# A change to a kernel

A Trainium2 kernel in raw Bass. Each change is traced through the code before it is run; then its result is given, and at the end why.

## The inputs

From the reference program:

~~~python
kernel_name = 'mk_adj_ffn_d1_adj_r2_aa1d55'
~~~

The reference program's inputs, by name, type and shape:

~~~text
x: float32 [64, 128, 128]
adj: float32 [128, 128]
L0_gnn_W1: float32 [128, 256]
L0_gnn_W2: float32 [256, 512]
L0_gnn_W3: float32 [512, 128]
L0_ffn_router_w: float32 [8, 128]
L0_ffn_w1: float32 [8, 128, 128]
L0_ffn_b1: float32 [8, 128]
L0_ffn_w2: float32 [8, 128, 128]
L0_ffn_b2: float32 [8, 128]
~~~

## The kernel

This version passes the check below. Parts that the changes do not touch are left out, as marked.

~~~python
import concourse.bass as bass
from concourse import mybir
from concourse.alu_op_type import AluOpType as ALU
from contextlib import ExitStack
def gnn_moe_kernel(
    nc: bass.Bass,
    x: bass.AP,
    adj_t: bass.AP,
    gnn_w1: bass.AP,
    gnn_w2: bass.AP,
    gnn_w3: bass.AP,
    router_t: bass.AP,
    ffn_w1: bass.AP,
    ffn_b1_t: bass.AP,
    ffn_w2: bass.AP,
    ffn_b2: bass.AP,
    out: bass.AP,
):
    f32 = mybir.dt.float32
    f32r = mybir.dt.float32r
    u32 = mybir.dt.uint32
    ACT = mybir.ActivationFunctionType
    AX = mybir.AxisListType.X
    GROUPS, P, GF = x.shape
    F = gnn_w1.shape[0]
    B = GF // F
    T = B * P
# ... lines 28 to 31 left out
    E = ffn_w1.shape[1]
    TOP = 2
    BANK = 512
    BN = 6
    EPS = 1e-5
    GUARD = 1e-12
    DONE = 16
    GATED_BUFS = 4
    POOL_LOWS = (4, 5)
    PARTS = 4
    LOOP_FROM, LOOP_TO = 4, GROUPS - 2
    ctx = ExitStack()
    with ctx:
        def sb(name, shape, dt=f32):
            return ctx.enter_context(nc.sbuf_tensor(name, shape, dt))
        def pb(name):
            return ctx.enter_context(nc.psum_tensor(name, [P, BANK], f32))
        def sem(name):
            return ctx.enter_context(nc.semaphore(name))
# ... lines 51 to 66 left out
        up_hi = sb("up_hi", [P, E, P], f32r)
        up_lo = sb("up_lo", [P, E, P], f32r)
# ... lines 69 to 74 left out
        b2_parts = sb("b2_parts", [PARTS * E, F], f32r)
# ... lines 76 to 91 left out
        x1 = sb("x1", [P, B, F])
        xhat2 = sb("xhat2", [P, B, F])
# ... lines 94 to 97 left out
        base = [sb(f"base{i}", [P, B, F]) for i in range(2)]
        xt = sb("xt", [P, T])
        xt_hi = [sb(f"xt_hi{i}", [P, T], f32r) for i in range(2)]
        xt_lo = [sb(f"xt_lo{i}", [P, T], f32r) for i in range(2)]
# ... lines 102 to 116 left out
        ct_sb = sb("ct_sb", [E, T])
        ct_parts = sb("ct_parts", [PARTS * E, T], f32r)
        gate = [sb(f"gate{i}", [P, E, T]) for i in range(2)]
        hid = [sb(f"hid{i}", [P, T]) for i in range(E)]
        gated = [sb(f"gated{i}", [P, T]) for i in range(GATED_BUFS)]
# ... lines 122 to 124 left out
        out_sb = [sb(f"out_sb{i}", [P, B, F]) for i in range(2)]
        ct_dram = nc.dram_tensor("ct_dram", [GROUPS, E, T], f32, kind="Internal").ap()
        chain_ps = pb("chain_ps")
        pair_ps = [pb(f"pair_ps{i}") for i in range(2)]
        turn_ps = pb("turn_ps")
        route_ps = pb("route_ps")
        hid_ps = [pb(f"hid_ps{i}") for i in range(2)]
        yt_ps = pb("yt_ps")
        early_ps = yt_ps
        graph_loaded = sem("graph_loaded")
        w1_loaded = sem("w1_loaded")
        w2_loaded = sem("w2_loaded")
        w3_loaded = sem("w3_loaded")
        router_loaded = sem("router_loaded")
        b1_loaded = sem("b1_loaded")
        b2_loaded = sem("b2_loaded")
        up_loaded = sem("up_loaded")
        down_loaded = sem("down_loaded")
        x_loaded = [sem(f"x_loaded{i}") for i in range(2)]
        ct_stored = sem("ct_stored")
        gate_loaded = [[sem(f"gate_loaded{i}{half}") for half in range(2)] for i in range(2)]
        out_stored = [sem(f"out_stored{i}") for i in range(2)]
        ident_zero = sem("ident_zero")
        consts_ready = sem("consts_ready")
        ids_int = sem("ids_int")
        a_ready = sem("a_ready")
        w1_split_hi = sem("w1_split_hi")
# ... lines 152 to 183 left out
        xhat2_done = sem("xhat2_done")
        base_done = sem("base_done")
# ... lines 186 to 189 left out
        logits_product = sem("logits_product")
        softmax_link = sem("softmax_link")
        shifted_done = sem("shifted_done")
        exps_done = sem("exps_done")
        combine_done = sem("combine_done")
        ct_product = sem("ct_product")
        ct_ready = sem("ct_ready")
        hid_product = sem("hid_product")
        hid_ready = sem("hid_ready")
        gated_ready = sem("gated_ready")
        gated_hi_ready = sem("gated_hi_ready")
        gated_lo_ready = sem("gated_lo_ready")
        gated_lo_pool_ready = sem("gated_lo_pool_ready")
# ... lines 203 to 206 left out
        out_ready = sem("out_ready")
        SOFTMAX_LINKS = 13
        def run_steps(eng, step):
            everything = dict(graph=True, next_group=True, load_ahead=True, select=True, experts=True)
            step(0, 0, **{**everything, "select": False, "experts": False})
            step(1, 1, **{**everything, "experts": False})
            step(2, 0, **everything)
            step(3, 1, **everything)
            with eng.Fori(LOOP_FROM // 2, LOOP_TO // 2, 1) as pair:
                for parity in range(2):
                    step(pair * 2 + parity, parity, **everything)
            step(LOOP_TO, 0, **{**everything, "load_ahead": False})
            step(LOOP_TO + 1, 1, **{**everything, "load_ahead": False, "next_group": False})
            step(GROUPS, 0, graph=False, next_group=False, load_ahead=False, select=True, experts=True)
            step(GROUPS + 1, 1, graph=False, next_group=False, load_ahead=False, select=False, experts=True)
        def lows_before(m, e):
            return m * (E - len(POOL_LOWS)) + sum(i not in POOL_LOWS for i in range(e + 1))
        def turns_late(s):
            return isinstance(s, int) and s < 3
        def ah_ahead(s):
            return isinstance(s, int) and 0 < s < 3
        def landed(group, parity, dmas=1):
            return (group - parity) * (DONE * dmas // 2) + DONE * dmas
        block = ctx.enter_context(nc.Block())
        @block.sync
        def _(sp):
            sp.dma_start(x_sb[0][:], x[0].rearrange("p (b f) -> p b f", b=B)).then_inc(x_loaded[0], DONE)
            sp.dma_start(adj_sb[:], adj_t).then_inc(graph_loaded, DONE)
            sp.dma_start(w1_raw[:], gnn_w1).then_inc(w1_loaded, DONE)
            sp.dma_start(w2_raw[:], gnn_w2.rearrange("(c p) h -> p c h", p=P)).then_inc(w2_loaded, DONE)
            sp.dma_start(x_sb[1][:], x[1].rearrange("p (b f) -> p b f", b=B)).then_inc(x_loaded[1], DONE)
            sp.dma_start(w3g[:], gnn_w3.rearrange("(c p) f -> p c f", p=P)).then_inc(w3_loaded, DONE)
            sp.dma_start(router[:], router_t).then_inc(router_loaded, DONE)
            sp.dma_start(b1_sb[:], ffn_b1_t).then_inc(b1_loaded, DONE)
            sp.wait_ge(b2_zero, 1)
            for part in range(1, PARTS):
                sp.dma_start(b2_raw[part * E:(part + 1) * E, :], ffn_b2).then_inc(b2_loaded, DONE)
            sp.dma_start(up_raw[:], ffn_w1).then_inc(up_loaded, DONE)
            sp.dma_start(down_raw[:], ffn_w2).then_inc(down_loaded, DONE)
            sp.wait_ge(b2_split, 1)
            last_rows = slice((PARTS - 1) * E, PARTS * E)
            sp.dma_start(b2_parts[last_rows, :].bitcast(f32), b2_lo[last_rows, :].bitcast(f32)).then_inc(b2_stacked, DONE)
            def step(s, parity, graph, next_group, load_ahead, select, experts):
                c, m = s - 1, s - 2
                if load_ahead:
                    x_from = x[bass.ds(s + 2, 1)].rearrange("o p (b f) -> (o p) b f", b=B)
                    sp.wait_ge(x1_done, s + 1)
                    sp.dma_start(x_sb[parity][:], x_from).then_inc(x_loaded[parity], DONE)
                if select:
                    ct_to = ct_dram[bass.ds(c, 1)].rearrange("o e t -> (o e) t")
                    gate_from = (ct_dram[bass.ds(c, 1)].rearrange("o e t -> o (e t)").partition_broadcast(P)
                                 .rearrange("p o (h e t) -> p (o h) e t", h=2, e=E // 2))
                    if not (isinstance(s, int) and s < 3):
                        sp.wait_ge(yt_ready, c - 1)
                    sp.wait_ge(ct_ready, c + 1)
                    sp.dma_start(ct_to, ct_sb[:]).then_inc(ct_stored, DONE)
                    sp.wait_ge(ct_stored, (c + 1) * DONE)
                    for half in range(2):
                        sp.dma_start(gate[1 - parity][:, half * E // 2:(half + 1) * E // 2, :],
                                     gate_from[:, half, :, :]).then_inc(gate_loaded[1 - parity][half], DONE)
                if experts:
                    out_to = out[bass.ds(m, 1)].rearrange("o p (b f) -> (o p) b f", b=B)
                    sp.wait_ge(out_ready, m + 1)
                    sp.dma_start(out_to, out_sb[parity][:]).then_inc(out_stored[parity], DONE)
            run_steps(sp, step)
            for parity in range(2):
                sp.wait_ge(out_stored[parity], GROUPS // 2 * DONE)
        @block.gpsimd
        def _(pool):
            nc.gpsimd.memset(b2_raw[:], 0.0).then_inc(b2_zero, 1)
            nc.gpsimd.memset(ident[:], 0.0).then_inc(ident_zero, 1)
            nc.gpsimd.memset(neg_half[:], -0.5)
            nc.gpsimd.memset(neg_one[:], -1.0)
            nc.gpsimd.memset(eps[:], EPS)
            nc.gpsimd.memset(euler[:], 2.718281828459045)
            nc.gpsimd.iota(best_at[:, 0, 0:E], pattern=[[1, E]], base=0, channel_multiplier=0).then_inc(ids_int, 1)
            pool.wait_ge(ids_int, 1)
            nc.gpsimd.tensor_copy(expert_id[:], best_at[:, 0, 0:E])
            pool.wait_ge(ident_zero, 1)
            nc.gpsimd.affine_select(out=ident[:], in_=ident[:], compare_op=ALU.not_equal, fill=1.0, base=0,
                                    pattern=[[-1, P]], channel_multiplier=1).then_inc(consts_ready, 1)
            def root(group, moments_done, moments, var, var_done, rstd, rstd_done):
                pool.wait_ge(moments_done, group + 1)
                nc.gpsimd.tensor_tensor(var[:], moments[:, :, 1], eps[:], ALU.add).then_inc(var_done, 1)
                pool.wait_ge(var_done, group + 1)
                nc.gpsimd.tensor_tensor(rstd[:], var[:], neg_half[:], ALU.pow).then_inc(rstd_done, 1)
            def first_scales(group):
                root(group, moments1_done, moments1, var1, var1_done, rstd1, rstd1_done)
                pool.wait_ge(rstd1_done, group + 1)
                nc.gpsimd.tensor_tensor(neg_mean[:], moments1[:, :, 0], neg_one[:], ALU.mult).then_inc(neg_mean_done, 1)
                pool.wait_ge(neg_mean_done, group)
                nc.gpsimd.tensor_tensor(offset1[:], neg_mean[:], rstd1[:], ALU.mult).then_inc(offset1_done, 1)
            def step(s, parity, graph, next_group, load_ahead, select, experts):
                if select:
                    pool.wait_ge(shifted_done, s)
                    nc.gpsimd.tensor_tensor(exps[:].rearrange("p b e -> p (b e)"), euler[:],
                                            shifted[:].rearrange("p b e -> p (b e)"), ALU.pow).then_inc(exps_done, 1)
                if experts and (graph or select):
                    for e in POOL_LOWS:
                        pool.wait_ge(gated_hi_ready, (s - 2) * E + e + 1)
                        nc.gpsimd.tensor_tensor(gated_lo[e][:], gated[e % GATED_BUFS][:], gated_hi[e][:].bitcast(f32),
                                                ALU.subtract).then_inc(gated_lo_pool_ready, 1)
                if graph:
                    root(s, moments2_done, moments2, var2, var2_done, rstd2, rstd2_done)
                    if load_ahead:
                        first_scales(s + 2)
                    pool.wait_ge(xhat2_done, s + 1)
                    if experts:
                        pool.wait_ge(out_ready, s - 1)
                    nc.gpsimd.tensor_tensor(base[parity][:], x1[:], xhat2[:], ALU.add).then_inc(base_done, 1)
            pool.wait_ge(consts_ready, 1)
            root(0, moments1_done, moments1, var1, var1_done, rstd1, rstd1_done)
            first_scales(1)
            run_steps(pool, step)
        @block.vector
        def _(dve):
            def norm_moments(v, stats, moments, moments_done):
                for b in range(B):
                    nc.vector.bn_stats(stats[:, b, :], v[:, b, :])
                dve.drain()
                for b in range(B):
                    last = nc.vector.bn_aggr(moments[:, b, :], stats[:, b, :])
                last.then_inc(moments_done, 1)
            def normalise(v, moments, rstd, rstd_done, xhat, xhat_done, group):
                dve.wait_ge(rstd_done, group + 1)
                for b in range(B):
                    last = nc.vector.tensor_scalar(xhat[:, b, :], v[:, b, :], moments[:, b, 0:1], rstd[:, b:b + 1],
                                                   ALU.subtract, ALU.mult)
                last.then_inc(xhat_done, 1)
            def first_moments(group, parity):
                dve.wait_ge(x_loaded[parity], landed(group, parity))
                norm_moments(x_sb[parity], stats1, moments1, moments1_done)
            def round_off(lo, value, hi, hi_ready, count, lo_ready):
                dve.wait_ge(hi_ready, count)
                nc.vector.tensor_tensor(lo, value, hi.bitcast(f32), ALU.subtract).then_inc(lo_ready, 1)
            def gate_expert(m, parity, e, final=False):
                dve.wait_ge(hid_ready, m * E + e + 1)
                if e % (E // 2) == 0:
                    dve.wait_ge(gate_loaded[parity][e // (E // 2)], landed(m, parity))
                if e >= GATED_BUFS and final:
                    dve.wait_ge(final_down, e - GATED_BUFS + 1)
                elif e >= GATED_BUFS:
                    dve.wait_ge(gated_lo_ready, lows_before(m, e - GATED_BUFS))
                nc.vector.tensor_tensor(gated[e % GATED_BUFS][:], hid[e][:], gate[parity][:, e, :],
                                        ALU.mult).then_inc(gated_ready, 1)
            def gate_low(m, e):
                round_off(gated_lo[e][:], gated[e % GATED_BUFS][:], gated_hi[e][:], gated_hi_ready, m * E + e + 1,
                          gated_lo_ready)
            def shift_logits(c):
                dve.wait_ge(logits_product, c + 1)
                logits = route_ps[:, 0:B * E].rearrange("p (b e) -> p b e", b=B)
                nc.vector.tensor_reduce(top_logit[:], logits, AX, ALU.max).then_inc(softmax_link, 1)
                dve.wait_ge(softmax_link, c * SOFTMAX_LINKS + 1)
                nc.vector.tensor_tensor(shifted[:], logits, top_logit[:].unsqueeze(2).to_broadcast([P, B, E]),
                                        ALU.subtract).then_inc(shifted_done, 1)
            def select_experts(c):
                links = [1]
                def link(instruction, alone=False):
                    links[0] += 1
                    instruction.then_inc(softmax_link, 1)
                    if alone:
                        dve.drain()
                        return
                    dve.wait_ge(softmax_link, c * SOFTMAX_LINKS + links[0])
                dve.wait_ge(exps_done, c + 1)
                link(nc.vector.tensor_reduce(exp_sum[:], exps[:], AX, ALU.add))
                link(nc.vector.reciprocal(exp_inv[:], exp_sum[:]))
                link(nc.vector.tensor_tensor(probs[:], exps[:], exp_inv[:].unsqueeze(2).to_broadcast([P, B, E]),
                                             ALU.mult), alone=True)
                for b in range(B):
                    last = nc.vector.max(best[:, b, :], probs[:, b, :])
                link(last, alone=True)
                for b in range(B):
                    last = nc.vector.max_index(best_at[:, b, :], best[:, b, :], probs[:, b, :])
                link(last)
                nc.vector.tensor_copy(best_id[:], best_at[:, :, 0:TOP])
                link(nc.vector.tensor_tensor(pair_sum[:], best[:, :, 0], best[:, :, 1], ALU.add))
                link(nc.vector.tensor_scalar(pair_inv[:], pair_sum[:], GUARD, None, ALU.max))
                link(nc.vector.reciprocal(pair_sum[:], pair_inv[:]))
                nc.vector.tensor_tensor(pair_w[:], best[:, :, 0:TOP], pair_sum[:].unsqueeze(2).to_broadcast([P, B, TOP]),
                                        ALU.mult)
                link(nc.vector.tensor_tensor(
                    chosen[:], expert_id[:].unsqueeze(1).unsqueeze(1).to_broadcast([P, B, TOP, E]),
                    best_id[:].unsqueeze(3).to_broadcast([P, B, TOP, E]), ALU.is_equal))
                link(nc.vector.tensor_tensor(weighed[:], chosen[:], pair_w[:].unsqueeze(3).to_broadcast([P, B, TOP, E]),
                                             ALU.mult))
                if not (isinstance(c, int) and c == 0):
                    dve.wait_ge(ct_product, c)
                link(nc.vector.tensor_tensor(combine[:, :, 0, :], weighed[:, :, 0, :], weighed[:, :, 1, :], ALU.add))
                for part in (1, 3):
                    last = nc.vector.tensor_copy(combine[:, :, part, :].bitcast(f32r), combine[:, :, 0, :])
                link(last)
                assert links[0] == SOFTMAX_LINKS
                nc.vector.tensor_tensor(combine[:, :, 2, :], combine[:, :, 0, :], combine[:, :, 1, :],
                                        ALU.subtract).then_inc(combine_done, 1)
            def head_low(group, bank):
                round_off(ax_lo[:], bank[:], ax_hi[:], ax_hi_ready, group + 1, ax_lo_ready)
            def ah_low(group):
                for k in range(C1):
                    round_off(ah_lo[:, k, :], pair_ps[k][:], ah_hi[:, k, :], ah_hi_ready, group * C1 + k + 1, ah_lo_ready)
            def turned_low(group, parity):
                round_off(xt_lo[parity][:], turn_ps[:], xt_hi[parity][:], xt_hi_ready, group + 1, xt_lo_ready)
            def second_norm(s):
                normalise(x1, moments2, rstd2, rstd2_done, xhat2, xhat2_done, s)
            def write_out(m, parity):
                dve.wait_ge(y_product, m + 1)
                dve.wait_ge(base_done, m + 1)
                if not (isinstance(m, int) and m < 2):
                    dve.wait_ge(out_stored[parity], (m - parity) * (DONE // 2))
                nc.vector.tensor_tensor(out_sb[parity][:].rearrange("p b f -> p (b f)"), turn_ps[:],
                                        base[parity][:].rearrange("p b f -> p (b f)"), ALU.add).then_inc(out_ready, 1)
            def step(s, parity, graph, next_group, load_ahead, select, experts):
                c, m = s - 1, s - 2
                if graph:
                    if not ah_ahead(s):
                        ah_low(s)
# ... lines 423 to 452 left out
                    if not experts:
                        ah_low(s + 1)
                    dve.wait_ge(as3_product, s + 1)
                    if not (isinstance(s, int) and s == 0):
                        dve.wait_ge(base_done, s)
                    nc.vector.tensor_tensor(x1[:].rearrange("p b f -> p (b f)"), chain_ps[:],
                                            x_sb[parity][:].rearrange("p b f -> p (b f)"), ALU.add).then_inc(x1_done, 1)
                    dve.wait_ge(x1_done, s + 1)
                    norm_moments(x1, stats2, moments2, moments2_done)
                    if experts:
# ... lines 463 to 470 left out
                    if next_group and experts:
                        second_norm(s)
                        if load_ahead:
                            first_moments(s + 2, parity)
                    elif not next_group:
                        turned_low(s, parity)
                elif select:
                    shift_logits(c)
                    gate_expert(m, parity, 0)
                    for e in range(1, 4):
                        gate_expert(m, parity, e)
                        gate_low(m, e - 1)
                    select_experts(c)
                    gate_low(m, 3)
                    for e in range(4, E):
                        gate_expert(m, parity, e)
                    gate_low(m, 6)
                    gate_low(m, 7)
                else:
                    for e in range(E):
                        gate_expert(m, parity, e, final=True)
                if experts:
                    write_out(m, parity)
            def split(raw, hi, lo, hi_done, lo_done):
                nc.vector.tensor_copy(hi[:], raw[:]).then_inc(hi_done, 1)
                round_off(lo[:], raw[:], hi[:], hi_done, 1, lo_done)
            dve.wait_ge(graph_loaded, DONE)
            nc.vector.tensor_tensor(a_t[:], adj_sb[:], adj_sb[:], ALU.mult).then_inc(a_ready, 1)
            first_moments(0, 0)
            dve.wait_ge(w1_loaded, DONE)
            split(w1_raw, w1_hi, w1_lo, w1_split_hi, w1_split)
            normalise(x_sb[0], moments1, rstd1, rstd1_done, xhat1, xhat1_done, 0)
            first_moments(1, 1)
            dve.wait_ge(w2_loaded, DONE)
            split(w2_raw, w2_hi, w2_lo, w2_split_hi, w2_split)
            dve.wait_ge(b2_loaded, (PARTS - 1) * DONE)
            split(b2_raw, b2_parts, b2_lo, b2_split_hi, b2_split)
            head_low(0, chain_ps)
            dve.wait_ge(up_loaded, DONE)
            nc.vector.tensor_copy(up_hi[:], up_raw[:])
            dve.wait_ge(down_loaded, DONE)
            nc.vector.tensor_copy(down_hi[:], down_raw[:]).then_inc(ffn_split_hi, 1)
            dve.wait_ge(ffn_split_hi, 1)
            nc.vector.tensor_tensor(up_lo[:], up_raw[:], up_hi[:].bitcast(f32), ALU.subtract)
            nc.vector.tensor_tensor(down_lo[:], down_raw[:], down_hi[:].bitcast(f32), ALU.subtract).then_inc(ffn_split, 1)
            head_low(1, early_ps)
            dve.wait_ge(consts_ready, 1)
            run_steps(dve, step)
        @block.scalar
        def _(act):
            def expert_hidden(m, e):
                act.wait_ge(hid_product, m * E + e + 1)
                nc.scalar.activation(hid[e][:], hid_ps[e % 2][:], ACT.Gelu,
                                     bias=b1_sb[:, e:e + 1]).then_inc(hid_ready, 1)
            def expert_high(m, e):
                act.wait_ge(gated_ready, m * E + e + 1)
                nc.scalar.activation(gated_hi[e][:], gated[e % GATED_BUFS][:], ACT.Copy).then_inc(gated_hi_ready, 1)
            def graph_head(group, bank):
                act.wait_ge(ax_product, group + 1)
                nc.scalar.activation(ax_hi[:], bank[:], ACT.Copy).then_inc(ax_hi_ready, 1)
            def graph_hidden1(group, k, banks):
                act.wait_ge(h1_product, group * 2 + k + 1)
                nc.scalar.activation(h1[:, 2 * k:2 * k + 2, :].rearrange("p b h -> p (b h)"), banks[k][:],
                                     ACT.Relu).then_inc(h1_ready, 1)
            def ah_high(group):
                for k in range(C1):
                    act.wait_ge(ah_product, group * C1 + k + 1)
                    nc.scalar.activation(ah_hi[:, k, :], pair_ps[k][:], ACT.Copy).then_inc(ah_hi_ready, 1)
            def turned_high(group, parity):
                act.wait_ge(xt_product, group + 1)
                nc.scalar.activation(xt[:], turn_ps[:], ACT.Copy).then_inc(xt_ready, 1)
                nc.scalar.activation(xt_hi[parity][:], turn_ps[:], ACT.Copy).then_inc(xt_hi_ready, 1)
            def first_norm(group, parity, half):
                act.wait_ge(offset1_done, group)
                for b in (2 * half, 2 * half + 1):
                    last = nc.scalar.activation(xhat1[:, b, :], x_sb[parity][:, b, :], ACT.Identity,
                                                bias=offset1[:, b:b + 1], scale=rstd1[:, b:b + 1])
                if half == 1:
                    last.then_inc(xhat1_done, 1)
            def combine_out(c):
                act.wait_ge(ct_product, c + 1)
                if not (isinstance(c, int) and c == 0):
                    act.wait_ge(ct_stored, c * DONE)
                nc.scalar.activation(ct_sb[:], route_ps[0:E, :], ACT.Copy)
                nc.scalar.activation(ct_parts[:], route_ps[0:PARTS * E, :], ACT.Copy).then_inc(ct_ready, 1)
            def step(s, parity, graph, next_group, load_ahead, select, experts):
                c, m = s - 1, s - 2
                if graph:
                    if not ah_ahead(s):
                        ah_high(s)
# ... lines 561 to 569 left out
                    for j in range(C2):
                        act.wait_ge(h2_product, s * C2 + j + 1)
                        nc.scalar.activation(h2_t[:, j, :], pair_ps[j % 2][:], ACT.Relu).then_inc(h2_ready, 1)
                        if j == 1 and select and not experts:
                            turned_high(c, 1 - parity)
# ... lines 575 to 592 left out
                    act.wait_ge(s3_product, s + 1)
                    nc.scalar.activation(s3[:].rearrange("p b f -> p (b f)"), chain_ps[:], ACT.Copy).then_inc(s3_ready, 1)
                    if not experts:
                        if select:
# ... lines 597 to 607 left out
                        expert_high(m, 6)
                    if experts:
                        expert_high(m, 7)
                    if not next_group:
                        turned_high(s, parity)
                elif select:
                    for e in range(5):
                        expert_hidden(m, e)
                    expert_high(m, 0)
                    expert_hidden(m, 5)
                    expert_high(m, 1)
                    expert_hidden(m, 6)
                    expert_high(m, 2)
                    expert_hidden(m, 7)
                    expert_high(m, 3)
                    expert_hidden(m + 1, 0)
                    expert_hidden(m + 1, 1)
                    combine_out(c)
                    for e in range(4, E):
                        expert_high(m, e)
                    for e in range(2, 6):
                        expert_hidden(m + 1, e)
                else:
                    for e in range(6, E):
                        expert_hidden(m, e)
                if experts and (graph or select):
                    act.wait_ge(down_done, m + 1)
                    nc.scalar.activation(yt_sb[:], yt_ps[:], ACT.Copy).then_inc(yt_ready, 1)
                if next_group and experts:
                    graph_hidden1(s + 1, 0, pair_ps)
                    graph_hidden1(s + 1, 1, pair_ps)
# ... lines 639 to 646 left out
        @block.tensor
        def _(pe):
            def three_passes(dst, w_hi, w_lo, v_hi, v_lo, start, stop):
                nc.tensor.matmul(dst, w_hi, v_hi, start=start, stop=False)
                nc.tensor.matmul(dst, w_hi, v_lo, start=False, stop=False)
                return nc.tensor.matmul(dst, w_lo, v_hi, start=False, stop=stop)
            def expert_up(m, parity, e, first_waits=False):
                if e == 0:
                    pe.wait_ge(xt_lo_ready, m + 1)
                if e >= 2 or first_waits:
                    pe.wait_ge(hid_ready, m * E + e - 1)
                three_passes(hid_ps[e % 2][:], up_hi[:, e, :], up_lo[:, e, :], xt_hi[parity][:], xt_lo[parity][:],
                             True, True).then_inc(hid_product, 1)
            def expert_down(m, e):
                if e in POOL_LOWS:
                    pe.wait_ge(gated_lo_pool_ready, m * len(POOL_LOWS) + POOL_LOWS.index(e) + 1)
                else:
                    pe.wait_ge(gated_lo_ready, lows_before(m, e))
                last = three_passes(yt_ps[:], down_hi[:, e, :], down_lo[:, e, :], gated_hi[e][:], gated_lo[e][:],
                                    False, e == E - 1)
                if e == E - 1:
                    last.then_inc(down_done, 1)
            def graph_ax(group, bank):
                pe.wait_ge(xhat1_done, group + 1)
                if not (isinstance(group, int) and group < 3):
                    pe.wait_ge(x1_done, group)
                for b in range(B):
                    last = nc.tensor.matmul(bank[:, b * P:(b + 1) * P], xhat1[:, b, :], a_t[:], start=True, stop=True)
                last.then_inc(ax_product, 1)
            def graph_hidden1(group, k, banks):
                if k == 0:
                    pe.wait_ge(ax_lo_ready, group + 1)
                for b in (2 * k, 2 * k + 1):
                    dst = banks[k][:, (b % 2) * H1:(b % 2 + 1) * H1]
                    hi, lo = ax_hi[:, b * P:(b + 1) * P], ax_lo[:, b * P:(b + 1) * P]
                    nc.tensor.matmul(dst, hi, w1_hi[:], start=True, stop=False)
                    nc.tensor.matmul(dst, hi, w1_lo[:], start=False, stop=False)
                    last = nc.tensor.matmul(dst, lo, w1_hi[:], start=False, stop=True)
                last.then_inc(h1_product, 1)
            def graph_ah(group):
                pe.wait_ge(h1_ready, group * 2 + 1)
                for k in range(C1):
                    for b in range(B):
                        if k == 0 and b == 2:
                            pe.wait_ge(h1_ready, group * 2 + 2)
                        last = nc.tensor.matmul(pair_ps[k][:, b * P:(b + 1) * P], h1[:, b, k * P:(k + 1) * P], a_t[:],
                                                start=True, stop=True)
                    last.then_inc(ah_product, 1)
            def graph_hidden2(s, j):
                if j == 0:
                    pe.wait_ge(ah_lo_ready, (s + 1) * C1)
                if j >= 2:
                    pe.wait_ge(h2_ready, s * C2 + j - 1)
                for k in range(C1):
                    last = three_passes(pair_ps[j % 2][:], w2_hi[:, k, j * P:(j + 1) * P], w2_lo[:, k, j * P:(j + 1) * P],
                                        ah_hi[:, k, :], ah_lo[:, k, :], k == 0, k == C1 - 1)
                last.then_inc(h2_product, 1)
            def graph_out(s, j):
                pe.wait_ge(h2_ready, s * C2 + j + 1)
                if j == 0 and ah_ahead(s):
                    pe.wait_ge(x1_done, s)
                for b in range(B):
                    last = nc.tensor.matmul(chain_ps[:, b * F:(b + 1) * F], h2_t[:, j, b * P:(b + 1) * P], w3g[:, j, :],
                                            start=(j == 0 and b == 0), stop=(j == C2 - 1), skip_group_check=True)
                return last
            def combine_across(c):
                pe.wait_ge(combine_done, c + 1)
                for b in range(B):
                    last = nc.tensor.transpose(route_ps[0:PARTS * E, b * P:(b + 1) * P],
                                               combine[:, b, :, :].rearrange("p k e -> p (k e)"), ident[:])
                last.then_inc(ct_product, 1)
            def turn(group):
                pe.wait_ge(xhat2_done, group + 1)
                for b in range(B):
                    last = nc.tensor.transpose(turn_ps[:, b * P:(b + 1) * P], xhat2[:, b, :], ident[:])
                last.then_inc(xt_product, 1)
            def route(group):
                pe.wait_ge(xt_ready, group + 1)
                if not (isinstance(group, int) and group == 0):
                    pe.wait_ge(ct_ready, group)
                for b in range(B):
                    last = nc.tensor.matmul(route_ps[:, b * E:(b + 1) * E], xt[:, b * P:(b + 1) * P], router[:],
                                            start=True, stop=True)
                last.then_inc(logits_product, 1)
            def expert_biases(m):
                pe.wait_ge(ct_ready, m + 1)
                nc.tensor.matmul(yt_ps[:], b2_parts[:], ct_parts[:], start=True, stop=False)
            def expert_sum(m, turned):
                pe.wait_ge(xt_lo_ready, turned)
                pe.wait_ge(yt_ready, m + 1)
                for b in range(B):
                    last = nc.tensor.transpose(turn_ps[:, b * F:(b + 1) * F], yt_sb[:, b * P:(b + 1) * P], ident[:])
                last.then_inc(y_product, 1)
            def step(s, parity, graph, next_group, load_ahead, select, experts):
                c, m = s - 1, s - 2
                if graph:
# ... lines 743 to 751 left out
                    if not turns_late(s):
                        pe.wait_ge(out_ready, s - 2)
                        turn(c)
                    graph_hidden2(s, 0)
# ... lines 756 to 786 left out
                    nc.tensor.matmul(chain_ps[:], a_t[:], s3[:].rearrange("p b f -> p (b f)"), start=True,
                                     stop=True).then_inc(as3_product, 1)
                    if select:
                        combine_across(c)
# ... lines 791 to 795 left out
                        expert_down(m, 2)
                        expert_down(m, 3)
                    if experts:
                        expert_down(m, 4)
                        expert_down(m, 5)
                    if not next_group:
                        turn(s)
                    if experts:
                        expert_down(m, 6)
                        expert_down(m, 7)
                    if next_group and experts:
                        graph_hidden1(s + 1, 0, pair_ps)
                        graph_hidden1(s + 1, 1, pair_ps)
                    elif not next_group:
                        route(s)
                    if experts:
                        expert_sum(m, s if next_group else s + 1)
                elif select:
                    expert_up(m, parity, 0)
                    expert_biases(m)
                    for e in range(1, E):
                        expert_up(m, parity, e)
                    for e in range(3):
                        expert_down(m, e)
                    for e in range(2):
                        expert_up(m + 1, 1 - parity, e, first_waits=True)
                    combine_across(c)
                    expert_down(m, 3)
                    for e in range(2, 4):
                        expert_up(m + 1, 1 - parity, e)
                    for e in range(4, E):
                        expert_down(m, e)
                    for e in range(4, 6):
                        expert_up(m + 1, 1 - parity, e)
                    expert_sum(m, s)
                else:
                    for e in range(6, E):
                        expert_up(m, parity, e)
                    pe.wait_ge(ct_ready, m + 1)
                    pe.wait_ge(out_ready, m)
                    for b in range(B):
                        nc.tensor.matmul(turn_ps[:, b * F:(b + 1) * F], ct_parts[:, b * P:(b + 1) * P], b2_parts[:],
                                         start=b == 0, stop=False, skip_group_check=True)
                    for e in range(E):
                        pe.wait_ge(gated_ready, m * E + e + 1)
                        for b in range(B):
                            last = nc.tensor.matmul(turn_ps[:, b * F:(b + 1) * F], gated[e % GATED_BUFS][:, b * P:(b + 1) * P],
                                                    down_raw[:, e, :], start=False, stop=e == E - 1, skip_group_check=True)
                        last.then_inc(final_down if e < E - 1 else y_product, 1)
            pe.wait_ge(a_ready, 1)
            graph_ax(0, chain_ps)
            pe.wait_ge(w1_split, 1)
            graph_hidden1(0, 0, pair_ps)
# ... lines 849 to 857 left out
_OUT = "out_dram"
def kernel(x, adj, L0_gnn_W1, L0_gnn_W2, L0_gnn_W3, L0_ffn_router_w, L0_ffn_w1, L0_ffn_b1, L0_ffn_w2, L0_ffn_b2):
# ... lines 860 to 866 left out
    def grouped(a):
        return a.reshape(groups, per_group, nodes, features).transpose(0, 2, 1, 3).reshape(groups, nodes, -1)
# ... lines 869 to 882 left out
    for name, a in laid_out.items():
        a = np.ascontiguousarray(a)
        arrays[f"in_{name}"] = a
        args.append(nc.dram_tensor(f"in_{name}", a.shape, mb.dt.from_np(a.dtype), kind="ExternalInput").ap())
    out = nc.dram_tensor(_OUT, (groups, nodes, per_group * features), mb.dt.float32, kind="ExternalOutput").ap()
# ... lines 888 to 892 left out
~~~

## The check

Each version is built for the chip and then run in the instruction-level simulator with its race detector on. The run must end, and the outputs must be finite and agree with the reference within bounds. A version can fail by a data race, a semaphore race, a deadlock, NaN or inf, wrong values, a read of memory that it has not written, or a refusal by the build. The simulator fills memory that was never written with NaN and refuses most reads of bytes that still belong to an earlier tile. The race detector takes semaphore waits and drains, with what follows from them, as order. Queue order serves between TensorE's matmuls and transposes, except in the row-tile case below; on another engine it does not order a compute instruction's write after an earlier compute instruction's read, whatever the distance. It also counts as data races, when nothing orders them, two engines on one PSUM bank and 32-partition quadrant, reads included; two matmuls from different row tiles of one tiling mode into one bank and quadrant; and two Pool instructions in which different Q7 cores both read or both write the same 16 partitions, the cores being counted from each operand's start partition. A wait on an engine's compute instruction covers its earlier compute instructions. Most reads of SBUF or PSUM bytes last written under another tensor's name are refused, padding included.

## Change 1, to the kernel above

~~~diff
--- before.py
+++ after.py
@@ -38,6 +38,7 @@
     DONE = 16
     GATED_BUFS = 4
     POOL_LOWS = (4, 5)
+    GATE_PIECES = 4
     PARTS = 4
     LOOP_FROM, LOOP_TO = 4, GROUPS - 2
     ctx = ExitStack()
@@ -130,6 +131,8 @@
         route_ps = pb("route_ps")
         hid_ps = [pb(f"hid_ps{i}") for i in range(2)]
         yt_ps = pb("yt_ps")
+        all_hid_ps = hid_ps + pair_ps
+        final_ps = chain_ps
         early_ps = yt_ps
         graph_loaded = sem("graph_loaded")
         w1_loaded = sem("w1_loaded")
@@ -142,7 +145,7 @@
         down_loaded = sem("down_loaded")
         x_loaded = [sem(f"x_loaded{i}") for i in range(2)]
         ct_stored = sem("ct_stored")
-        gate_loaded = [[sem(f"gate_loaded{i}{half}") for half in range(2)] for i in range(2)]
+        gate_loaded = [[sem(f"gate_loaded{i}{piece}") for piece in range(GATE_PIECES)] for i in range(2)]
         out_stored = [sem(f"out_stored{i}") for i in range(2)]
         ident_zero = sem("ident_zero")
         consts_ready = sem("consts_ready")
@@ -193,6 +196,7 @@
         exps_done = sem("exps_done")
         combine_done = sem("combine_done")
         ct_product = sem("ct_product")
+        ct_sb_ready = sem("ct_sb_ready")
         ct_ready = sem("ct_ready")
         hid_product = sem("hid_product")
         hid_ready = sem("hid_ready")
@@ -255,15 +259,16 @@
                 if select:
                     ct_to = ct_dram[bass.ds(c, 1)].rearrange("o e t -> (o e) t")
                     gate_from = (ct_dram[bass.ds(c, 1)].rearrange("o e t -> o (e t)").partition_broadcast(P)
-                                 .rearrange("p o (h e t) -> p (o h) e t", h=2, e=E // 2))
+                                 .rearrange("p o (h e t) -> p (o h) e t", h=GATE_PIECES, e=E // GATE_PIECES))
                     if not (isinstance(s, int) and s < 3):
                         sp.wait_ge(yt_ready, c - 1)
-                    sp.wait_ge(ct_ready, c + 1)
+                    sp.wait_ge(ct_sb_ready, c + 1)
                     sp.dma_start(ct_to, ct_sb[:]).then_inc(ct_stored, DONE)
                     sp.wait_ge(ct_stored, (c + 1) * DONE)
-                    for half in range(2):
-                        sp.dma_start(gate[1 - parity][:, half * E // 2:(half + 1) * E // 2, :],
-                                     gate_from[:, half, :, :]).then_inc(gate_loaded[1 - parity][half], DONE)
+                    for piece in range(GATE_PIECES):
+                        some = slice(piece * E // GATE_PIECES, (piece + 1) * E // GATE_PIECES)
+                        sp.dma_start(gate[1 - parity][:, some, :],
+                                     gate_from[:, piece, :, :]).then_inc(gate_loaded[1 - parity][piece], DONE)
                 if experts:
                     out_to = out[bass.ds(m, 1)].rearrange("o p (b f) -> (o p) b f", b=B)
                     sp.wait_ge(out_ready, m + 1)
@@ -290,6 +295,11 @@
                 nc.gpsimd.tensor_tensor(var[:], moments[:, :, 1], eps[:], ALU.add).then_inc(var_done, 1)
                 pool.wait_ge(var_done, group + 1)
                 nc.gpsimd.tensor_tensor(rstd[:], var[:], neg_half[:], ALU.pow).then_inc(rstd_done, 1)
+            def residual(group, parity):
+                pool.wait_ge(xhat2_done, group + 1)
+                if not (isinstance(group, int) and group < 2):
+                    pool.wait_ge(out_ready, group - 1)
+                nc.gpsimd.tensor_tensor(base[parity][:], x1[:], xhat2[:], ALU.add).then_inc(base_done, 1)
             def first_scales(group):
                 root(group, moments1_done, moments1, var1, var1_done, rstd1, rstd1_done)
                 pool.wait_ge(rstd1_done, group + 1)
@@ -297,10 +307,13 @@
                 pool.wait_ge(neg_mean_done, group)
                 nc.gpsimd.tensor_tensor(offset1[:], neg_mean[:], rstd1[:], ALU.mult).then_inc(offset1_done, 1)
             def step(s, parity, graph, next_group, load_ahead, select, experts):
+                c = s - 1
                 if select:
                     pool.wait_ge(shifted_done, s)
                     nc.gpsimd.tensor_tensor(exps[:].rearrange("p b e -> p (b e)"), euler[:],
                                             shifted[:].rearrange("p b e -> p (b e)"), ALU.pow).then_inc(exps_done, 1)
+                if select and not graph:
+                    residual(c, 1 - parity)
                 if experts and (graph or select):
                     for e in POOL_LOWS:
                         pool.wait_ge(gated_hi_ready, (s - 2) * E + e + 1)
@@ -310,10 +323,8 @@
                     root(s, moments2_done, moments2, var2, var2_done, rstd2, rstd2_done)
                     if load_ahead:
                         first_scales(s + 2)
-                    pool.wait_ge(xhat2_done, s + 1)
-                    if experts:
-                        pool.wait_ge(out_ready, s - 1)
-                    nc.gpsimd.tensor_tensor(base[parity][:], x1[:], xhat2[:], ALU.add).then_inc(base_done, 1)
+                    if next_group:
+                        residual(s, parity)
             pool.wait_ge(consts_ready, 1)
             root(0, moments1_done, moments1, var1, var1_done, rstd1, rstd1_done)
             first_scales(1)
@@ -341,8 +352,10 @@
                 nc.vector.tensor_tensor(lo, value, hi.bitcast(f32), ALU.subtract).then_inc(lo_ready, 1)
             def gate_expert(m, parity, e, final=False):
                 dve.wait_ge(hid_ready, m * E + e + 1)
-                if e % (E // 2) == 0:
-                    dve.wait_ge(gate_loaded[parity][e // (E // 2)], landed(m, parity))
+                if e % (E // GATE_PIECES) == 0:
+                    dve.wait_ge(gate_loaded[parity][e // (E // GATE_PIECES)], landed(m, parity))
+                if e == 0 and final:
+                    dve.wait_ge(gated_lo_pool_ready, m * len(POOL_LOWS))
                 if e >= GATED_BUFS and final:
                     dve.wait_ge(final_down, e - GATED_BUFS + 1)
                 elif e >= GATED_BUFS:
@@ -408,12 +421,12 @@
                 round_off(xt_lo[parity][:], turn_ps[:], xt_hi[parity][:], xt_hi_ready, group + 1, xt_lo_ready)
             def second_norm(s):
                 normalise(x1, moments2, rstd2, rstd2_done, xhat2, xhat2_done, s)
-            def write_out(m, parity):
+            def write_out(m, parity, bank):
                 dve.wait_ge(y_product, m + 1)
                 dve.wait_ge(base_done, m + 1)
                 if not (isinstance(m, int) and m < 2):
                     dve.wait_ge(out_stored[parity], (m - parity) * (DONE // 2))
-                nc.vector.tensor_tensor(out_sb[parity][:].rearrange("p b f -> p (b f)"), turn_ps[:],
+                nc.vector.tensor_tensor(out_sb[parity][:].rearrange("p b f -> p (b f)"), bank[:],
                                         base[parity][:].rearrange("p b f -> p (b f)"), ALU.add).then_inc(out_ready, 1)
             def step(s, parity, graph, next_group, load_ahead, select, experts):
                 c, m = s - 1, s - 2
@@ -474,13 +487,14 @@
                             first_moments(s + 2, parity)
                     elif not next_group:
                         turned_low(s, parity)
+                        shift_logits(s)
                 elif select:
-                    shift_logits(c)
-                    gate_expert(m, parity, 0)
-                    for e in range(1, 4):
+                    for e in range(4):
                         gate_expert(m, parity, e)
-                        gate_low(m, e - 1)
+                    gate_low(m, 0)
+                    gate_low(m, 1)
                     select_experts(c)
+                    gate_low(m, 2)
                     gate_low(m, 3)
                     for e in range(4, E):
                         gate_expert(m, parity, e)
@@ -489,8 +503,13 @@
                 else:
                     for e in range(E):
                         gate_expert(m, parity, e, final=True)
-                if experts:
-                    write_out(m, parity)
+                        if e == 1:
+                            write_out(m - 1, 1 - parity, turn_ps)
+                if graph:
+                    if experts:
+                        write_out(m, parity, turn_ps)
+                elif not select:
+                    write_out(m, parity, final_ps)
             def split(raw, hi, lo, hi_done, lo_done):
                 nc.vector.tensor_copy(hi[:], raw[:]).then_inc(hi_done, 1)
                 round_off(lo[:], raw[:], hi[:], hi_done, 1, lo_done)
@@ -518,9 +537,9 @@
             run_steps(dve, step)
         @block.scalar
         def _(act):
-            def expert_hidden(m, e):
+            def expert_hidden(m, e, banks=hid_ps):
                 act.wait_ge(hid_product, m * E + e + 1)
-                nc.scalar.activation(hid[e][:], hid_ps[e % 2][:], ACT.Gelu,
+                nc.scalar.activation(hid[e][:], banks[e % len(banks)][:], ACT.Gelu,
                                      bias=b1_sb[:, e:e + 1]).then_inc(hid_ready, 1)
             def expert_high(m, e):
                 act.wait_ge(gated_ready, m * E + e + 1)
@@ -551,7 +570,7 @@
                 act.wait_ge(ct_product, c + 1)
                 if not (isinstance(c, int) and c == 0):
                     act.wait_ge(ct_stored, c * DONE)
-                nc.scalar.activation(ct_sb[:], route_ps[0:E, :], ACT.Copy)
+                nc.scalar.activation(ct_sb[:], route_ps[0:E, :], ACT.Copy).then_inc(ct_sb_ready, 1)
                 nc.scalar.activation(ct_parts[:], route_ps[0:PARTS * E, :], ACT.Copy).then_inc(ct_ready, 1)
             def step(s, parity, graph, next_group, load_ahead, select, experts):
                 c, m = s - 1, s - 2
@@ -611,25 +630,22 @@
                     if not next_group:
                         turned_high(s, parity)
                 elif select:
-                    for e in range(5):
-                        expert_hidden(m, e)
-                    expert_high(m, 0)
-                    expert_hidden(m, 5)
-                    expert_high(m, 1)
-                    expert_hidden(m, 6)
-                    expert_high(m, 2)
-                    expert_hidden(m, 7)
-                    expert_high(m, 3)
-                    expert_hidden(m + 1, 0)
-                    expert_hidden(m + 1, 1)
+                    for e in range(E):
+                        expert_hidden(m, e, all_hid_ps)
+                        if e >= 3 and e < 7:
+                            expert_high(m, e - 3)
+                    for e in range(3):
+                        expert_hidden(m + 1, e, all_hid_ps)
                     combine_out(c)
-                    for e in range(4, E):
-                        expert_high(m, e)
-                    for e in range(2, 6):
-                        expert_hidden(m + 1, e)
+                    expert_high(m, 4)
+                    expert_high(m, 5)
+                    expert_hidden(m + 1, 3, all_hid_ps)
+                    expert_high(m, 6)
+                    expert_high(m, 7)
+                    for e in range(4, 7):
+                        expert_hidden(m + 1, e, all_hid_ps)
                 else:
-                    for e in range(6, E):
-                        expert_hidden(m, e)
+                    expert_hidden(m, 7, all_hid_ps)
                 if experts and (graph or select):
                     act.wait_ge(down_done, m + 1)
                     nc.scalar.activation(yt_sb[:], yt_ps[:], ACT.Copy).then_inc(yt_ready, 1)
@@ -650,13 +666,13 @@
                 nc.tensor.matmul(dst, w_hi, v_hi, start=start, stop=False)
                 nc.tensor.matmul(dst, w_hi, v_lo, start=False, stop=False)
                 return nc.tensor.matmul(dst, w_lo, v_hi, start=False, stop=stop)
-            def expert_up(m, parity, e, first_waits=False):
+            def expert_up(m, parity, e, banks=hid_ps):
                 if e == 0:
                     pe.wait_ge(xt_lo_ready, m + 1)
-                if e >= 2 or first_waits:
-                    pe.wait_ge(hid_ready, m * E + e - 1)
-                three_passes(hid_ps[e % 2][:], up_hi[:, e, :], up_lo[:, e, :], xt_hi[parity][:], xt_lo[parity][:],
-                             True, True).then_inc(hid_product, 1)
+                if e >= len(banks) or isinstance(m, int) and m == GROUPS - 1:
+                    pe.wait_ge(hid_ready, m * E + e + 1 - len(banks))
+                three_passes(banks[e % len(banks)][:], up_hi[:, e, :], up_lo[:, e, :], xt_hi[parity][:],
+                             xt_lo[parity][:], True, True).then_inc(hid_product, 1)
             def expert_down(m, e):
                 if e in POOL_LOWS:
                     pe.wait_ge(gated_lo_pool_ready, m * len(POOL_LOWS) + POOL_LOWS.index(e) + 1)
@@ -799,6 +815,7 @@
                         expert_down(m, 4)
                         expert_down(m, 5)
                     if not next_group:
+                        expert_up(m + 1, 1 - parity, 0, all_hid_ps)
                         turn(s)
                     if experts:
                         expert_down(m, 6)
@@ -811,35 +828,31 @@
                     if experts:
                         expert_sum(m, s if next_group else s + 1)
                 elif select:
-                    expert_up(m, parity, 0)
+                    expert_up(m, parity, 1, all_hid_ps)
                     expert_biases(m)
-                    for e in range(1, E):
-                        expert_up(m, parity, e)
+                    for e in range(2, E):
+                        expert_up(m, parity, e, all_hid_ps)
                     for e in range(3):
                         expert_down(m, e)
-                    for e in range(2):
-                        expert_up(m + 1, 1 - parity, e, first_waits=True)
+                    for e in range(3):
+                        expert_up(m + 1, 1 - parity, e, all_hid_ps)
                     combine_across(c)
                     expert_down(m, 3)
-                    for e in range(2, 4):
-                        expert_up(m + 1, 1 - parity, e)
+                    for e in range(3, 7):
+                        expert_up(m + 1, 1 - parity, e, all_hid_ps)
                     for e in range(4, E):
                         expert_down(m, e)
-                    for e in range(4, 6):
-                        expert_up(m + 1, 1 - parity, e)
+                    expert_up(m + 1, 1 - parity, 7, all_hid_ps)
                     expert_sum(m, s)
                 else:
-                    for e in range(6, E):
-                        expert_up(m, parity, e)
                     pe.wait_ge(ct_ready, m + 1)
-                    pe.wait_ge(out_ready, m)
                     for b in range(B):
-                        nc.tensor.matmul(turn_ps[:, b * F:(b + 1) * F], ct_parts[:, b * P:(b + 1) * P], b2_parts[:],
+                        nc.tensor.matmul(final_ps[:, b * F:(b + 1) * F], ct_parts[:, b * P:(b + 1) * P], b2_parts[:],
                                          start=b == 0, stop=False, skip_group_check=True)
                     for e in range(E):
                         pe.wait_ge(gated_ready, m * E + e + 1)
                         for b in range(B):
-                            last = nc.tensor.matmul(turn_ps[:, b * F:(b + 1) * F], gated[e % GATED_BUFS][:, b * P:(b + 1) * P],
+                            last = nc.tensor.matmul(final_ps[:, b * F:(b + 1) * F], gated[e % GATED_BUFS][:, b * P:(b + 1) * P],
                                                     down_raw[:, e, :], start=False, stop=e == E - 1, skip_group_check=True)
                         last.then_inc(final_down if e < E - 1 else y_product, 1)
             pe.wait_ge(a_ready, 1)
~~~

### Trace

1. Hunks in order.
- `GATE_PIECES = 4`; `all_hid_ps` = hid_ps0, hid_ps1, pair_ps0, pair_ps1; `final_ps = chain_ps`.
- `gate_loaded` becomes 2x4 semaphores; new `ct_sb_ready`.
- SP: waits on `ct_sb_ready`; four gate DMAs of two experts each.
- Pool: `residual` is pulled out; for the last group it moves to the select step.
- DVE: piece waits, a `gated_lo_pool_ready` wait at final e=0, `write_out` takes a bank, `shift_logits(s)` moves into the last graph step, the select step is reordered, `write_out(G-2)` moves into the final step (G = GROUPS).
- ACT: `expert_hidden` takes banks; `ct_sb_ready` increment; tail reordered.
- PE: `expert_up` takes banks and a new wait; expert 0 of G-2 is issued in step G-1; the final sum goes to chain_ps without the `out_ready` wait.

2. Gate DMAs. The view `h=4, e=2` gives piece p experts 2p, 2p+1. Each semaphore gets 16 per group of its parity; `landed(m, parity)` is (m-parity)*8+16: group 0 16, group 2 32. DVE waits at e = 0, 2, 4, 6, the first expert of each piece. The overwrite of gate[1-parity] follows `yt_ready >= c-1`, which needs every gate read of group c-2. One DMA per semaphore is in flight, so no partial counts mix. Closed.

3. `ct_sb_ready` is raised by the copy that writes ct_sb; SP reads only ct_sb. The next overwrite waits `ct_stored, c * DONE`. Route_ps is still guarded by `ct_ready` in `route`, raised after the second copy. Closed.

4. Default banks. The old wait was m*E+e-1 for e >= 2; the new one is m*E+e+1-2, the same. For four banks and e >= 4 it is m*8+e-3, which is hidden(m, e-4), the last reader of that bank. For m = G-1, e=0 it waits (G-1)*8-3 = (G-2)*8+5, hidden(G-2,4), which used hid_ps0; e=3 waits hidden(G-2,7) on pair_ps1; e=7 waits hidden(G-1,3). The counts are right.

5. First users for G-2, e = 0..3, without a wait. e=1: hid_ps1 was read by hidden(G-3,7); PE has passed `expert_down(m, 7)`, whose `gated_lo_ready` follows gate 7 and so hidden 7. e=2, 3: pair_ps was read by the h2 Relus, and `graph_out` waits `h2_ready` for each j; `ah_low` is covered by `ah_lo_ready`. At s=G-1 no `graph_hidden1` follows. e=0: hid_ps0 was read by hidden(G-3,6), and the up now comes after `expert_down(m, 5)`, hence after `gated_lo_pool_ready` for 5, hence after high(G-3,5). Whether hidden 6 precedes high 5 on ACT is in left-out lines of step; that remains a residual doubt. Its xt wait, `xt_lo_ready, m + 1` = G-1, concerns turned_low(G-2), whose turn is issued earlier in this step; parity 1-1=0 selects xt_hi[0], right for G-2.

6. hid SBUF writes. hidden(G-1,0..2) overwrite hid[0..2] after highs 0..3, which wait `gated_ready` through gate 3. hidden(G-1,3) follows high 5; hidden(G-1,4..7) follow high 7. Each previous reader gate(G-2,e) is done. hidden(G-2,e) follows high(G-3,7). Closed.

7. Deadlock in select, m=G-2, c=G-1.
- PE: up 1, biases, up 2..7, down 0..2, up(G-1,0..2), combine_across, down 3, up(G-1,3..6), down 4..7, up(G-1,7), sum.
- ACT: hidden 0..3, high 0, hidden 4, high 1, hidden 5, high 2, hidden 6, high 3, hidden 7, hidden(G-1,0..2), combine_out, highs 4, 5, hidden(G-1,3), highs 6, 7, hidden(G-1,4..6), yt.
- DVE: gates 0..3, lows 0, 1, select_experts, lows 2, 3, gates 4..7, lows 6, 7.

Ups 4..7 need hidden 0..3; ACT interleaves highs whose gates 0..3 need only hidden 0..3. down 2 needs low 2 after select_experts, which needs exps from Pool, and those need only step G-1's shift. combine_across then needs combine_done, already past. Highs 4, 5 need gates 4, 5, which need lows 0, 1. up(G-1,6) needs hidden(G-1,2), issued before combine_out. up(G-1,7) needs hidden(G-1,3), issued after high 5. No cycle.

8. `shift_logits(s)` at s=G-1: it waits logits_product G. PE's route(s) needs xt from turned_high(s) and down 6, 7, whose lows must precede since turned_low(s) stood here already. write_out(G-3) comes later on DVE, and expert_sum follows route. softmax_link before it stands at (G-1)*13, and it waits (G-1)*13+1, then select_experts continues with links 2..13. Rewriting `shifted` needs exps(G-2) finished; the same step's select_experts waits `exps_done`, though its call sits in left-out lines. route_ps is next written by combine_across, behind combine_done. Closed on the printed evidence.

9. `residual`. In step G it waits xhat2_done G and `out_ready` G-2, that is write_out(G-3), last reader of base[1]. write_out(G-3) stands at the end of step G-1 on DVE, so no wait on a later event. x1 and xhat2 are not rewritten afterwards. base_done runs in group order; write_out(G-2) needs G-1, the last one G. For groups 0 and 1 no wait is needed, as base is fresh. Pool's exps come first and rely on nothing later. Closed.

10. gated buffers. In select, gates 0..3 overwrite gated[0..3] after write_out(G-3), whose y_product follows all downs, hence lows and highs of G-3. In the final step, gate 0 overwrites gated[0]: the Pool low 4 read is closed by `gated_lo_pool_ready, m * len(POOL_LOWS)` = 2(G-1), gate 1 by the same for low 5; high reads are covered because gate_low 7 waited `gated_hi_ready` for 8. Gates 2, 3 follow DVE's own gate_low 6, 7 reads, for which queue order is not enough; but `if e == 1: write_out(m - 1, ...)` waits y_product G-1, which follows down 6 and 7 and so both lows. Closed exactly there.

11. PSUM at the tail. expert_sum(G-2) overwrites turn_ps after write_out(G-3): PE's down 0 waits gated_lo, issued after it on DVE. The final sum uses chain_ps, last read for x1 at s=G-1; turn(s) waited xhat2_done after that. Dropping `out_ready` is therefore harmless, as turn_ps is no longer its target. `start=b == 0` clears the whole bank's bits once, as the Trainium skill's PSUM page describes, and other columns overwrite first and add later. y_product counts G-1 from expert_sum, then G, both on PE in order. gates 4..7 wait final_down 1..4; matmuls e=0, 1 need only gates 0, 1. write_out(G-2) needs the sum, issued before the final step on PE. No cycle.

12. SP: step G waits out_ready G-1 only after its gate DMAs are issued, so gate(G-1,0) and gate(G-1,1), which precede write_out(G-2) on DVE, can proceed. out_sb[0] is guarded by out_stored (G-2)*8. Closed.

13. Forecast: no printed fault. The riskiest new access is gates 2 and 3 of the final step over gated, closed by the y_product wait in write_out(G-2). The remaining doubt is the early expert 0 write to hid_ps0 against hidden(G-3,6), resting on left-out order. A pass is expected.

Verdict before the run: it passes the check (chance of passing: 82 in 100).

### Result

The version passed the check.

## Why change 1 passed

A near version failed with a data race:

~~~text
RaceCondition: Single-core race (core 0)
WRITE(gated0) without proper synchronization with prior op READ(gated0) which is Pool instruction #169, but this WRITE is only synchronized with Pool instructions through #167.
Prior Instruction I-435 :  PL TensorTensor wait:S[gated_hi_ready]>=117 out=[dt.float32r@gated_lo4_set:[[512, 128], [1, 512]]] in=[dt.float32@gated0_set:[[512, 128], [1, 512]], dt.float32@gated_hi4_set:[[512, 128], [1, 512]]] op=AluOpType.subtract  update:S[gated_lo_pool_ready]++1
[cut]
~~~

From that version to this one:

~~~diff
--- before.py
+++ after.py
@@ -355,4 +355,6 @@
                 if e % (E // GATE_PIECES) == 0:
                     dve.wait_ge(gate_loaded[parity][e // (E // GATE_PIECES)], landed(m, parity))
+                if e == 0 and final:
+                    dve.wait_ge(gated_lo_pool_ready, m * len(POOL_LOWS))
                 if e >= GATED_BUFS and final:
                     dve.wait_ge(final_down, e - GATED_BUFS + 1)
~~~

The tight place is the first gate of the final step, `gate_expert(m, parity, 0, final=True)`, which overwrites `gated[0]`. Pool's subtraction for expert 4 of the previous group reads that buffer, since 4 % `GATED_BUFS` is 0.

Before the change, `write_out` ended the select step. Its `y_product` wait followed `expert_down(m, 4)` and `expert_down(m, 5)`, and through `gated_lo_pool_ready` both Pool reads. The change moves that `write_out` to after gate 1 of the final step, so gates 0 and 1 lose this order; gates 2 and 3 keep it.

The new `dve.wait_ge(gated_lo_pool_ready, m * len(POOL_LOWS))` restores it. Counting both Pool lows of every group before m, it covers experts 4 and 5 together.

The near version lacks only that wait. Its message names the Pool read: `gated_hi_ready` >= 117 = 14*8+4+1, expert 4 of group 14, writing `gated_lo4`. The unprinted writer is likely final gate 0 of group 15, for which the wait is 30. DVE was ordered only through Pool #167, likely `exps`; then come `residual` and this read, #169.

The rule, from the check's text and the message: a write needs a semaphore path from an earlier read on another engine. That gate 1 would race next with expert 5 is not run.

The trace in hindsight. Step 10 decided it: it closes gate 0 against low 4 and gate 1 against low 5 with the added wait, and gates 2 and 3 with `write_out`. Step 13 ranks gates 2 and 3 as riskiest; the near run broke on `gated0`.

Step 7 is false in "need only hidden 0..3": gates 0 and 2 also wait on `gate_loaded` pieces 0 and 1. Step 11 is false in "need only gates 0, 1": `pe.wait_ge(ct_ready, m + 1)` precedes those matmuls. Neither makes a cycle.

Step 5 (hidden 6 against the early `hid_ps0` write, and the h2 order) and step 8 rested partly on left-out lines. The pass settles those doubts for the simulator's check, not for the chip.

To carry over. When a consumer such as `write_out` is moved later on its queue, list the buffer reuses that its wait was also ordering, and check that each write now ahead of it comes after a wait or a drain that covers every earlier reader, including one on another engine.
